# A change to a kernel

A Trainium2 kernel in raw Bass. Each change is traced through the code before it is run; then its result is given, and at the end why.

## The inputs

From the reference program:

~~~python
kernel_name = 'mk_perceiver_d1_seqx_r8_bb6c4f'
~~~

The reference program's inputs, by name, type and shape:

~~~text
x: float32 [64, 32, 128]
ctx_1024: float32 [64, 257, 128]
L0_xattn_w1: float32 [128, 512]
L0_xattn_b1: float32 [512]
L0_xattn_w2: float32 [512, 128]
L0_xattn_b2: float32 [128]
L0_xattn_g1: float32 [128]
L0_xattn_beta1: float32 [128]
L0_xattn_g2: float32 [128]
L0_xattn_beta2: float32 [128]
L0_xattn_g3: float32 [128]
L0_xattn_beta3: float32 [128]
L0_attn_Wq: float32 [2, 128, 128]
L0_attn_Wk: float32 [2, 128, 128]
L0_attn_Wv: float32 [2, 128, 128]
L0_attn_Wb: float32 [2, 128, 8]
L0_attn_Wo: float32 [2, 128, 128]
L0_attn_onorm_w: float32 [2, 16]
L0_attn_norm1_w: float32 [2, 128]
L0_attn_norm2_w: float32 [2, 128]
L0_attn_Wg: float32 [2, 128, 704]
L0_attn_Wd: float32 [2, 352, 128]
L0_attn_final_norm_w: float32 [128]
L0_ffn_gate_w: float32 [32, 128]
L0_ffn_gate_bias: float32 [32]
L0_ffn_w_gate: float32 [32, 64, 128]
L0_ffn_w_up: float32 [32, 64, 128]
L0_ffn_w_down: float32 [32, 128, 64]
L0_ffn_sh_gate: float32 [128, 128]
L0_ffn_sh_up: float32 [128, 128]
L0_ffn_sh_down: float32 [128, 128]
~~~

## The kernel

This version passes the check below. Parts that the changes do not touch are left out, as marked.

~~~python
from contextlib import ExitStack
import concourse.bass as bass
from concourse import mybir
F32 = mybir.dt.float32
I32 = mybir.dt.int32
BF16 = mybir.dt.bfloat16
ALU = mybir.AluOpType
ACT = mybir.ActivationFunctionType
AX = mybir.AxisListType
P = 128
D = 128
NJ = 16
GT = 4
GW = GT * D
NU = 2
IT = NJ // (GT * NU)
NA, S = 4, 32
KEYS = 257
FFC = 4
L = 2
H, DK = 8, 16
NG = NJ // GT
B32 = 32
NB = GT * H
SYS = NB * B32
LEVELS = (2, 4, 8, 16)
QKVB = 3 * D + H
INTER = 352
IC = [(0, 128), (128, 128), (256, 96)]
E = 32
EI = 64
NPAIR = E // 2
NGRP = 8
TOPG = 4
SCALE_ATT = float(D) ** -0.5
EPS_LN, EPS_RMS = 1e-5, 1e-6
NEG = -1e30
RSQRT_MAGIC = float(0x5F3759DF)
REPLACED = -3e38
ROUTE_SCALE = 2.5
G1, BE1, G2, BE2, G3, BE3, B2, FINALW = range(8)
C_N1, C_N2, C_ON, C_B1 = 0, L, 2 * L, 3 * L
C_G1, C_G2 = 3 * L + FFC, 3 * L + FFC + 2
class Steps:
    def __init__(self, eng, sem):
        self.eng, self.sem, self.n = eng, sem, 0
    def counted(self, ins):
        ins.then_inc(self.sem, 1)
        self.n += 1
        return self.n
    def reached(self, n):
        self.eng.wait_ge(self.sem, n)
    def after(self, ins):
        self.reached(self.counted(ins))
    def end(self):
        self.eng.sem_clear(self.sem)
def need(eng, sem, it, k, per=NU):
    eng.wait_ge(sem, it * per + (k + 1))
def merge(main, side):
    steps, put = [], 0
    for n, step in enumerate(main):
        steps.append(step)
        upto = len(side) * (n + 1) // (len(main) - 3)
        while put < min(upto, len(side)):
            steps.append(side[put])
            put += 1
    return steps
def schedule():
    def prep(l, pr):
        kinds = (["ln"] if l == 0 else []) + ["n1", "tr", "pj0", "pj1", "sq", "rs", "kq", "kt0", "kt1"]
        return [(k, l, pr) for k in kinds]
    def solve(l, pr):
        kinds = ["gram0", "gram1", "gram2", "gram3", "xt"]
        for lv in range(len(LEVELS)):
            kinds += [f"y{lv}", f"z{lv}"]
        return [(k, l, pr) for k in kinds + ["u0", "w", "u1", "o", "onorm"]]
    def out(l, pr):
        kinds = ["otr", "wo", "n2", "mtr", "gu0", "gu1", "gu2", "down"] + (["fin"] if l == L - 1 else [])
        return [(k, l, pr) for k in kinds]
    steps = prep(0, 0)
    steps += merge(solve(0, 0), prep(0, 1))
    steps += merge(solve(0, 1), out(0, 0) + prep(1, 0))
    steps += merge(solve(1, 0), out(0, 1) + prep(1, 1))
    steps += merge(solve(1, 1), out(1, 0))
    return steps + out(1, 1)
STEPS = schedule()
def perceiver(nc, x, ctx_t, ctx_z, ctx_last, rows, cols, w1, w2, wqkvb, wo, wgu, wd, gate_t, gate_bias,
              we_gate, we_up, we_down, sh_gate, sh_up, sh_down, ident_in, causal_in, spread_in, before_in, out):
    with ExitStack() as stack:
        def sb(name, shape, dt=F32):
            return stack.enter_context(nc.sbuf_tensor(name, shape, dt))
        def sem(name):
            return stack.enter_context(nc.semaphore(name))
        psum = stack.enter_context(nc.psum_tensor("psum", [P, 8 * 512], F32))
        banks = [psum[:, i * 512:(i + 1) * 512] for i in range(8)]
        ident = sb("ident", [P, P])
        causal = sb("causal", [P, S])
        spread = sb("spread", [96, NPAIR * P], BF16)
        before = sb("before", [P, NGRP * NGRP])
        rowv = sb("rowv", [P, 8, D])
        colv = sb("colv", [P, 3 * L + FFC + 4])
        gb1s = sb("gb1s", [P, 2])
        gbias = sb("gbias", [P, E])
        w1_sb = sb("w1_sb", [P, FFC * P])
        w2_sb = sb("w2_sb", [P, FFC, D])
        wqkvb_sb = sb("wqkvb_sb", [P, L, QKVB])
        wo_sb = sb("wo_sb", [P, L, D])
        wgu_sb = sb("wgu_sb", [P, L, 2 * INTER])
        wd_sb = sb("wd_sb", [P, L, 3, D])
        gate_sb = sb("gate_sb", [P, E])
        weg_sb = sb("weg_sb", [P, NPAIR + 1, P])
        weu_sb = sb("weu_sb", [P, NPAIR + 1, P])
        wed_sb = sb("wed_sb", [P, NPAIR + 1, D])
        neg_half, eps_ln, eps_rms = sb("neg_half", [P, 64]), sb("eps_ln", [P, 64]), sb("eps_rms", [P, 64])
        XA = sb("XA", [P, NJ * D])
        x_mid = nc.dram_tensor("x_mid", (P, NJ * D), F32, kind="Internal").ap()
        X = sb("X", [P, NJ * D])
        R = sb("R", [P, NJ * D])
        zlast = sb("zlast", [P, NJ * D])
        NRING = 8
        arena = sb("arena", [P, NRING * (NA * KEYS + 2 * NA * D)])
        zt_ring = arena[:, 0:NRING * NA * KEYS].rearrange("p (n c) -> p n c", n=NRING)
        z_ring = arena[:, NRING * NA * KEYS:].rearrange("p (n c) -> p n c", n=NRING)
        yr = [sb(f"yr{u}", [P, 2 * GT, D]) for u in range(NU)]
        y = [yr[u][:, 0:GT, :] for u in range(NU)]
        yn = [sb(f"yn{u}", [P, GT, D]) for u in range(NU)]
        r = [yr[u][:, GT:2 * GT, :] for u in range(NU)]
        yT = [sb(f"yT{u}", [P, GW]) for u in range(NU)]
# ... lines 129 to 143 left out
        NT = NU * GT
# ... lines 145 to 155 left out
        act_o = sb("act_o", [P, 2 * GW])
        def carve(flat):
            at = [0]
            def take(shape, parts=P, dt=F32):
# ... lines 160 to 165 left out
                if dt is not F32:
                    piece = piece.bitcast(dt)
                if len(shape) == 1:
                    return piece
                names = "abc"[:len(shape)]
                return piece.rearrange(f"p ({' '.join(names)}) -> p {' '.join(names)}",
                                       **{k: v for k, v in zip(names, shape)})
            return take
        take = carve(arena[:, :])
        BQ = [take((2 * GW,)) for g in range(NG)]
        KT = [[take((GW,)) for par in range(2)] for g in range(NG)]
        VB = [take((GW,)) for g in range(NG)]
        TT = [take((SYS,)) for k in range(NU)]
        NL = [take((SYS,)) for k in range(NU)]
        BD = [take((SYS,)) for k in range(NU)]
        XX = BQ
        OFF = [mid[:, k * 2 * SYS:(k + 1) * 2 * SYS] for k in range(NU)]
        YS = [zlast[:, k * GW:(k + 1) * GW] for k in range(NU)]
        UU = [zlast[:, (NU + k) * GW:(NU + k + 1) * GW] for k in range(NU)]
        take = carve(sb("small", [P, 192])[:, :])
        eye32, strict, causal1, pairs = take((B32,)), take((B32,)), take((B32,)), take((B32 // 2,))
        lower = [take((B32 // 2,)) for s in LEVELS]
        head_of = [take((1,)) for par in range(2)]
        NH = GT * 2 * H
        hsum, hve, hrs = (t[:, :, :].rearrange("p j k -> p (j k)") for t in (s1[0], s1[1], p1[0]))
        hm = [qkv[u].rearrange("p j c -> p (j c)").rearrange("p (c n) -> p c n", c=3) for u in range(NU)]
        take = carve(pc[:, :, :].rearrange("p n c -> p (n c)"))
        sg = take((NT, E))
        sc, msk, rep, comb = take((NT, E)), take((NT, E)), take((NT, E)), take((NT, E))
        gs = take((4, NT * NGRP))
        gmask = take((NT * NGRP,))
        pmx, pmn = take((NT * NGRP, 2)), take((NT * NGRP, 2))
        top8 = take((NT, 8))
        den, share = take((NT,)), take((NT,))
        take = carve(pcT[:, :, :].rearrange("p n c -> p (n c)"))
        cmp1, cmp2 = take((NT * NGRP, NGRP)), take((NT * NGRP, NGRP))
        take = carve(arena[:, :])
        cf = [take((GW,), E) for u in range(NU)]
        c3 = [take((GW,), 3 * E, BF16) for u in range(NU)]
        cmid = [take((GW,), E, BF16) for u in range(NU)]
        act_g = [act_o[:, u * GW:(u + 1) * GW] for u in range(NU)]
        scrap = [sb(f"scrap{u}", [P, 1]) for u in range(NU)]
        scrap2 = [sb(f"scrap2{u}", [P, 1]) for u in range(NU)]
        act_gu = [hT[u][:, 0, :] for u in range(NU)]
        act_a = [hT[u][:, 1, :] for u in range(NU)]
        x_in, const_in, zlast_in, w_in = sem("x_in"), sem("const_in"), sem("zlast_in"), sem("w_in")
        ring_in = [sem(f"ring_in{i}") for i in range(NRING)]
        consts_made, gb1s_made = sem("consts_made"), sem("gb1s_made")
        dve_steps, pool_steps = sem("dve_steps"), sem("pool_steps")
        a_var, a_rstd, a_norm, a_scaled = sem("a_var"), sem("a_rstd"), sem("a_norm"), sem("a_scaled")
        a_y, a_tr, a_yT = sem("a_y"), sem("a_tr"), sem("a_yT")
        sa_scores, sa_shift, sa_exp, sa_pT, sa_out = (sem("sa_scores"), sem("sa_shift"), sem("sa_exp"),
                                                      sem("sa_pT"), sem("sa_out"))
        ca_scores, ca_max, ca_exp, ca_tr, ca_pT, ca_out = (sem("ca_scores"), sem("ca_max"), sem("ca_exp"),
                                                           sem("ca_tr"), sem("ca_pT"), sem("ca_out"))
        ff_up, ff_h, ff_out, ff_res = sem("ff_up"), sem("ff_h"), sem("ff_out"), sem("ff_res")
        x_done, x_out, x_home, masks_made, d_steps = sem("x_done"), sem("x_out"), sem("x_home"), sem("masks_made"), sem("d_steps")
        d_var, d_rstd = sem("d_var"), sem("d_rstd")
        (q_r, q_ss, q_rr, q_h, q_tr, q_hT, q_proj, q_silu, q_sq, q_beta, q_vb, q_k, q_kb, k_tr, k_qtr, k_btr, k_kt, k_bq,
         k_bk) = map(sem, (
             "q_r", "q_ss", "q_rr", "q_h", "q_tr", "q_hT", "q_proj", "q_silu", "q_sq", "q_beta", "q_vb", "q_k", "q_kb",
             "k_tr", "k_qtr", "k_btr", "k_kt", "k_bq", "k_bk"))
        def slots(name):
            return [sem(f"{name}_{k}") for k in range(NU)]
        (g_mm, g_diag, g_off, s_eye, s_x, s_ymm, s_y, s_zmm, s_u0mm, s_u0, s_wmm, s_v1, s_u1mm, s_u1, s_omm, s_osq) = map(
            slots, ("g_mm", "g_diag", "g_off", "s_eye", "s_x", "s_ymm", "s_y", "s_zmm", "s_u0mm", "s_u0", "s_wmm",
                    "s_v1", "s_u1mm", "s_u1", "s_omm", "s_osq"))
        (o_n, o_tr, o_oT, o_wo, r1_ready, m_ss, m_rr, m_h, m_tr, m_hT, m_gu, m_silu, m_a, m_out, r2_ready, f_ss,
         f_rr) = map(sem, (
             "o_n", "o_tr", "o_oT", "o_wo", "r1_ready", "m_ss", "m_rr", "m_h", "m_tr", "m_hT", "m_gu", "m_silu", "m_a",
             "m_out", "r2_ready", "f_ss", "f_rr"))
        e_var, e_rstd, e_h, e_tr, e_hT, e_log, e_sig, e_comb, e_ctr, e_c3, e_mid, e_cf = (
            sem("e_var"), sem("e_rstd"), sem("e_h"), sem("e_tr"), sem("e_hT"), sem("e_log"), sem("e_sig"),
            sem("e_comb"), sem("e_ctr"), sem("e_c3"), sem("e_mid"), sem("e_cf"))
        x_gate, x_silu, x_gu, x_a, x_down = sem("x_gate"), sem("x_silu"), sem("x_gu"), sem("x_a"), sem("x_down")
        e_acc, e_otr, e_xo = sem("e_acc"), sem("e_otr"), sem("e_xo")
        out_done = [sem(f"out_done{u}") for u in range(NU)]
        consts = [(ident, ident_in), (causal, causal_in), (before, before_in),
                  (colv, cols)]
        N_CONST = 16 * (len(consts) + 1 + 1)
        weights = [(w1_sb, w1), (w2_sb, w2), (spread[:, :].bitcast(mybir.dt.uint16), spread_in), (wqkvb_sb, wqkvb), (wo_sb, wo), (wgu_sb, wgu), (wd_sb, wd),
                   (gate_sb, gate_t), (weg_sb, we_gate), (weu_sb, we_up), (wed_sb, we_down)]
        shared = [(weg_sb, sh_gate), (weu_sb, sh_up), (wed_sb, sh_down)]
        N_WEIGHT = 16 * (len(weights) + len(shared))
        def whole(t):
            if isinstance(t, bass.AP):
                return t
            return t[:, :] if len(t.shape) == 2 else t[:, :, :] if len(t.shape) == 3 else t[:, :, :, :]
        def tile_of(t, it, u, jj):
            return t[:, bass.ds(it * (NU * GW) + (u * GW + jj * D), D)]
        def group_of(t, it, u):
            return t[:, bass.ds(it * (NU * GW) + u * GW, GW)]
        def bc(ap, shape):
            return ap.to_broadcast(shape)
        def gcols(t, g):
            return t[:, g * GW:(g + 1) * GW]
        def even_blocks(t, s):
            return t.rearrange("p (b t s) -> p b t s", t=2, s=s)[:, :, 0, :]
        def system(n):
            half, hp, t2, par = n // 16, n // 4 % 4, n // 2 % 2, n % 2
            return half * 2 + t2, hp * 2 + par
        def head_cols(n):
            t, h = system(n)
            return slice(t * D + h * DK, t * D + (h + 1) * DK)
        block = stack.enter_context(nc.Block())
        @block.sync
        def _(sp):
# ... lines 273 to 277 left out
            def load_ctx(half):
                for n in range(NRING):
                    if half > 0:
                        sp.wait_ge(ca_out, (half - 1) * NT + n + 1)
                    sp.dma_start(zt_ring[:, n, :], ctx_t[half * NRING + n]).then_inc(ring_in[n], 16)
                    sp.dma_start(z_ring[:, n, :], ctx_z[half * NRING + n]).then_inc(ring_in[n], 16)
# ... lines 284 to 293 left out
            for it in range(IT):
                sp.wait_ge(x_done, (it + 1) * NU)
                half = slice(it * NU * GW, (it + 1) * NU * GW)
                sp.dma_start(x_mid[:, half], XA[:, half]).then_inc(x_out, 16)
            sp.wait_ge(x_out, 16 * IT)
            for a in range(NA):
                tb, t0 = a // 2, 16 * (a % 2)
                for s2 in range(2):
                    p0 = tb * 64 + s2 * B32 + t0
                    sp.dma_start(X[p0:p0 + NJ, :].rearrange("j (t d) -> j t d", d=D),
                                 x_mid[a * S + s2:(a + 1) * S:2, :].rearrange("t (j d) -> j t d", d=D)).then_inc(x_home, 16)
            for it in range(IT):
                for u in range(NU):
# ... lines 307 to 318 left out
        def _(pe):
            def transposes(bank, src, u, ready):
                for jj in range(GT):
                    last = pe.transpose(bank[:, jj * D:(jj + 1) * D], src[u][:, jj, :], ident[:, :])
                last.then_inc(ready, 1)
            pe.wait_ge(const_in, N_CONST)
            with pe.Fori(0, IT) as it:
# ... lines 326 to 345 left out
                for u in range(NU):
                    need(pe, a_norm, it, u, per=2 * NU)
                    transposes(banks[6 + u], yn, u, a_tr)
                def scores(n):
                    u, jj = divmod(n, GT)
                    need(pe, a_yT, it, NU + u, per=3 * NU)
                    pe.wait_ge(ring_in[n], 32 * it + 32)
                    for a in range(NA):
                        last = pe.matmul(banks[n % 2][a * S:a * S + S, 0:KEYS],
                                         yT[u][:, jj * D + a * S:jj * D + a * S + S],
                                         zt_ring[:, n, a * KEYS:(a + 1) * KEYS], start=True, stop=True)
                    last.then_inc(ca_scores, 1)
                def turn(n):
                    need(pe, ca_exp, it, n, per=NT)
                    for c in range(2):
                        last = pe.transpose(banks[2 + n % 2][:, c * P:(c + 1) * P], pc[:, n, c * P:(c + 1) * P],
                                            ident[:, :])
                    last.then_inc(ca_tr, 1)
                def attend(n):
                    u, jj = divmod(n, GT)
                    need(pe, ca_pT, it, n, per=NT)
                    for a in range(NA):
                        for c in range(2):
                            last = pe.matmul(banks[4 + u][a * S:a * S + S, jj * D:(jj + 1) * D],
                                             pcT[:, n, c * P + a * S:c * P + a * S + S],
                                             z_ring[:, n, (c * NA + a) * D:(c * NA + a + 1) * D],
                                             start=(c == 0), stop=(c == 1))
                    last.then_inc(ca_out, 1)
# ... lines 374 to 380 left out
                for u in range(NU):
                    need(pe, a_norm, it, NU + u, per=2 * NU)
                    transposes(banks[6 + u], yn, u, a_tr)
                pe.wait_ge(w_in, N_WEIGHT)
                for u in range(NU):
# ... lines 386 to 398 left out
            def solve_y(k, lv, g):
                s = LEVELS[lv]
                for n in range(NB):
                    for c in range(4):
                        rows_ = slice(c * B32, (c + 1) * B32)
                        sys_ = slice(n * B32, (n + 1) * B32)
                        last = pe.matmul(
                            banks[4 + 2 * k][rows_, n * DK:(n + 1) * DK].rearrange("p (b s) -> p b s", s=s),
                            NL[k][rows_, sys_], even_blocks(XX[g][rows_, sys_], s), start=True, stop=True)
                return last
            def solve_z(k):
                for n in range(NB):
                    for c in range(4):
                        rows_ = slice(c * B32, (c + 1) * B32)
                        last = pe.matmul(banks[5 + 2 * k][rows_, n * DK:(n + 1) * DK],
                                         TT[k][rows_, n * B32:(n + 1) * B32],
                                         YS[k][rows_, n * DK:(n + 1) * DK], start=True, stop=True)
                return last
# ... lines 417 to 431 left out
            def blocks(bank, lhs, rhs, pairs_, fresh=None):
                for n in range(NB):
                    for c, (row, col) in enumerate(pairs_):
                        first = True if fresh is None else fresh and n == 0
                        last = pe.matmul(bank[col * B32:(col + 1) * B32, head_cols(n)],
                                         lhs[row * B32:(row + 1) * B32, n], rhs[row * B32:(row + 1) * B32, head_cols(n)],
                                         start=first, stop=True, skip_group_check=fresh is not None)
                return last
            def by_pair(bank, jj):
                return bank[:, jj * D:(jj + 1) * D].rearrange("p (s b q) -> p b s q", s=2, b=2)
            def of_systems(t):
                return t.rearrange("p (n q) -> p n q", q=B32)
            for kind, l, pr in STEPS:
                pi = l * 2 + pr
                for u in range(NU):
                    g = pr * NU + u
                    i = l * NG + g
                    b0, b1 = banks[2 * u], banks[2 * u + 1]
                    s0, s1_ = banks[4 + 2 * u], banks[5 + 2 * u]
                    if kind == "tr":
                        pe.wait_ge(q_h, i + 1)
                        if i >= NU:
                            pe.wait_ge(k_bk, i - NU + 1)
                        transposes(b0, yn, u, q_tr)
                    elif kind in ("pj0", "pj1"):
                        part = int(kind[2])
# ... lines 458 to 480 left out
                    elif kind[:4] == "gram":
                        q = int(kind[4])
                        if q == 0:
                            pe.wait_ge(k_bk, i + 1)
                            if i >= NU:
                                pe.wait_ge(o_n, i - NU + 1)
                        else:
                            pe.wait_ge(g_off[u], pi * 4 + q)
                        gram(u, g, q).then_inc(g_mm[u], 1)
                    elif kind[0] == "y":
                        lv = int(kind[1])
                        pe.wait_ge(s_x[u], pi * 5 + lv + 1)
                        if lv == 0:
                            pe.wait_ge(g_off[u], pi * 4 + 4)
                        solve_y(u, lv, g).then_inc(s_ymm[u], 1)
                    elif kind[0] == "z":
                        lv = int(kind[1])
                        pe.wait_ge(s_y[u], pi * 4 + lv + 1)
                        solve_z(u).then_inc(s_zmm[u], 1)
                    elif kind == "u0":
                        pe.wait_ge(s_x[u], pi * 5 + 5)
                        pe.wait_ge(q_vb, i + 1)
                        blocks(s0, of_systems(TT[u]), VB[g], ((0, 0), (1, 1))).then_inc(s_u0mm[u], 1)
                    elif kind == "w":
                        pe.wait_ge(s_u0[u], pi + 1)
                        off = OFF[u].rearrange("p (n c q) -> p n c q", c=2, q=B32)
                        blocks(s0, off[:, :, 1, :], UU[u], ((0, 2), (1, 3)), fresh=True)
                        blocks(s1_, off[:, :, 0, :], UU[u], ((0, 2), (1, 3))).then_inc(s_wmm[u], 1)
                        blocks(s0, of_systems(BD[u]), UU[u], ((0, 0), (1, 1)))
                    elif kind == "u1":
                        pe.wait_ge(s_v1[u], pi + 1)
                        for n in range(NB):
                            for c in (2, 3):
                                rows_ = slice(c * B32, (c + 1) * B32)
                                last = pe.matmul(s1_[rows_, head_cols(n)], TT[u][rows_, n * B32:(n + 1) * B32],
                                                 YS[u][rows_, head_cols(n)], start=True, stop=True)
                        last.then_inc(s_u1mm[u], 1)
                    elif kind == "o":
                        pe.wait_ge(s_u1[u], pi + 1)
                        blocks(s0, of_systems(BD[u]), UU[u], ((2, 2), (3, 3)), fresh=False).then_inc(s_omm[u], 1)
                    elif kind == "otr":
                        pe.wait_ge(o_n, i + 1)
                        pe.wait_ge(k_bk, min(i + NU + 1, L * NG))
                        if i >= NU:
                            pe.wait_ge(r2_ready, i - NU + 1)
                        transposes(b0, yn, u, o_tr)
                    elif kind == "wo":
                        pe.wait_ge(o_oT, i + 1)
                        for jj in range(GT):
                            last = pe.matmul(b1[:, jj * D:(jj + 1) * D], yT[u][:, jj * D:(jj + 1) * D], wo_sb[:, l, :],
                                             start=True, stop=True)
                        last.then_inc(o_wo, 1)
                    elif kind == "mtr":
                        pe.wait_ge(m_h, i + 1)
                        transposes(b0, yn, u, m_tr)
                    elif kind[:2] == "gu":
                        c = int(kind[2])
                        f0, fn = IC[c]
                        if c == 0:
                            pe.wait_ge(m_hT, i + 1)
                        else:
                            pe.wait_ge(m_silu, 3 * pi * NU + (c - 1) * NU + u + 1)
                        pe.matmul(b0[0:fn, :], wgu_sb[:, l, f0:f0 + fn], yT[u][:, :], start=True, stop=True)
                        if c > 0:
                            pe.wait_ge(m_a, 3 * pi * NU + (c - 1) * NU + u + 1)
                        pe.matmul(b1[0:fn, :], wgu_sb[:, l, INTER + f0:INTER + f0 + fn], yT[u][:, :],
                                  start=True, stop=True).then_inc(m_gu, 1)
                    elif kind == "down":
                        pe.wait_ge(m_a, 3 * pi * NU + 2 * NU + u + 1)
                        for jj in range(GT):
                            for c, (f0, fn) in enumerate(IC):
                                last = pe.matmul(b0[:, jj * D:(jj + 1) * D], hm[u][0:fn, c, jj * D:(jj + 1) * D],
                                                 wd_sb[0:fn, l, c, :], start=(c == 0), stop=(c == 2))
                        last.then_inc(m_out, 1)
            with pe.Fori(0, IT) as it:
                for u in range(NU):
                    need(pe, e_h, it, u)
                    transposes(banks[4 * u], yn, u, e_tr)
                for u in range(NU):
                    need(pe, e_hT, it, u)
# ... lines 561 to 564 left out
                def gate_up(p, u):
                    n = (p + 1) * NU + u
                    if n >= NU:
                        need(pe, x_a, it, n - NU, per=(NPAIR + 1) * NU)
                    w = p % (NPAIR + 1)
                    pe.matmul(banks[4 * u][:, :], weg_sb[:, w, :], yT[u][:, :], start=True, stop=True)
                    last = pe.matmul(banks[4 * u + 1][:, :], weu_sb[:, w, :], yT[u][:, :], start=True, stop=True)
                    if p >= 0:
                        last = pe.matmul(banks[4 * u + 2][:, :], spread[:, p * P:(p + 1) * P], c3[u][:, :],
                                         start=True, stop=True)
                    last.then_inc(x_gate, 1)
                def down(p, u):
                    n = (p + 1) * NU + u
                    need(pe, x_a, it, n, per=(NPAIR + 1) * NU)
                    pe.matmul(banks[4 * u + 3][:, :], wed_sb[:, p % (NPAIR + 1), :], act_a[u][:, :],
                              start=(p == -1), stop=(p == NPAIR - 1), skip_group_check=True).then_inc(x_down, 1)
# ... lines 581 to 590 left out
                order = [(p, u) for p in range(NPAIR) for u in range(NU)]
                for n in range(len(order) + NU):
                    if n < len(order):
                        if n < NU:
                            need(pe, e_c3, it, n)
# ... lines 596 to 605 left out
        def _(act):
            def copy(out_, in_, scale=1.0):
                return act.activation(out_, in_, ACT.Copy, scale=scale)
# ... lines 609 to 616 left out
                    need(act, sa_shift, it, u)
                    act.activation(p1[u][:, :, :], s1[u][:, :, :], ACT.Exp, scale=SCALE_ATT).then_inc(sa_exp, 1)
                for u in range(NU):
                    need(act, a_tr, it, NU + u, per=3 * NU)
                    act.activation(yT[u][:, :], banks[6 + u][:, :], ACT.Identity, bias=gb1s[:, 1:2],
                                   scale=gb1s[:, 0:1]).then_inc(a_yT, 1)
                for n in range(NT):
                    need(act, ca_max, it, n, per=NT)
                    act.activation(pc[:, n, :], banks[n % 2][:, 0:KEYS], ACT.Exp, bias=nmax[:, n:n + 1],
                                   accum_out=rsum[:, n:n + 1]).then_inc(ca_exp, 1)
                for u in range(NU):
                    need(act, a_tr, it, 2 * NU + u, per=3 * NU)
                    act.activation(yT[u][:, :], banks[6 + u][:, :], ACT.Identity, bias=colv[:, C_G2 + 1:C_G2 + 2],
                                   scale=colv[:, C_G2:C_G2 + 1]).then_inc(a_yT, 1)
                for u in range(NU):
                    for c in range(FFC):
                        need(act, ff_up, it, u * FFC + c, per=NU * FFC)
                        act.activation(hT[u][:, c, :], banks[2 * u + c % 2][:, :], ACT.Relu,
                                       bias=colv[:, C_B1 + c:C_B1 + c + 1]).then_inc(ff_h, 1)
            def squares(src, u, done):
                for jj in range(GT):
                    last = act.activation(act_g[u][:, jj * D:(jj + 1) * D], src[:, jj * D:(jj + 1) * D], ACT.Square,
                                          scale=float(D) ** -0.5, accum_out=ss[u][:, jj:jj + 1])
                last.then_inc(done, 1)
            act.wait_ge(masks_made, 1)
            for kind, l, pr in STEPS:
                pi = l * 2 + pr
                for u in range(NU):
                    g = pr * NU + u
                    i = l * NG + g
                    b0, b1 = banks[2 * u], banks[2 * u + 1]
                    s0, s1_ = banks[4 + 2 * u], banks[5 + 2 * u]
                    if kind == "n1":
                        if l == 0:
                            act.wait_ge(q_r, i + 1)
                        else:
                            act.wait_ge(r2_ready, i - NG + 1)
                        squares(gcols(R, g), u, q_ss)
                    elif kind == "tr":
                        act.wait_ge(q_tr, i + 1)
                        copy(yT[u][:, :], b0, colv[:, C_N1 + l:C_N1 + l + 1]).then_inc(q_hT, 1)
                    elif kind in ("pj0", "pj1"):
                        part = int(kind[2])
                        act.wait_ge(q_proj, pi * 4 + part * 2 + u + 1)
                        if part == 0 and i >= NU:
                            act.wait_ge(q_vb, i - NU + 1)
                        both = psum[:, 2 * u * 512:(2 * u + 2) * 512].rearrange("p (j c) -> p j c", j=2)
                        act.activation(qkv[u][:, part * 2:part * 2 + 2, :], both[:, :, 0:3 * D], ACT.Silu)
                        act.activation(th[u][:, part * 2:part * 2 + 2, :], both[:, :, 3 * D:QKVB], ACT.Tanh,
                                       scale=0.5).then_inc(q_silu, 1)
                    elif kind == "sq":
                        act.wait_ge(q_silu, pi * 4 + 2 + u + 1)
                        act.activation(sq[u].rearrange("p (j c) -> p j c", j=GT), qkv[u][:, :, 0:2 * D],
                                       ACT.Square).then_inc(q_sq, 1)
                    elif kind == "kt0":
                        act.wait_ge(k_tr, i + 1)
                        for par in range(2):
                            last = copy(KT[g][par], b0, head_of[par])
                        last.then_inc(k_kt, 1)
                        act.wait_ge(k_qtr, i + 1)
                        copy(BQ[g].rearrange("p (n c q) -> p n c q", c=2, q=B32)[:, :, 1, :],
                             b1.rearrange("p (n q) -> p n q", q=B32)).then_inc(k_bq, 1)
                    elif kind == "kt1":
                        act.wait_ge(k_btr, i + 1)
                        copy(BQ[g].rearrange("p (n c q) -> p n c q", c=2, q=B32)[:, :, 0, :],
                             b0.rearrange("p (n q) -> p n q", q=B32)).then_inc(k_bk, 1)
                    elif kind[:4] == "gram":
                        q = int(kind[4])
                        if q == 0:
                            copy(TT[u].rearrange("p (n q) -> p n q", q=B32),
                                 bc(eye32.unsqueeze(1), [P, NB, B32])).then_inc(s_eye[u], 1)
                        act.wait_ge(g_diag[u], pi * 4 + q + 1)
                        n0 = q * 8
                        copy(OFF[u][0:64, n0 * 64:(n0 + 8) * 64].rearrange("p (n c) -> p n c", c=64),
                             psum[0:64, (4 + 2 * u) * 512:(6 + 2 * u) * 512].rearrange("p (n c) -> p n c", c=D)[:, :, 64:128]
# ... lines 692 to 707 left out
                    elif kind == "n2":
                        act.wait_ge(r1_ready, i + 1)
                        squares(gcols(R, g), u, m_ss)
                    elif kind == "mtr":
                        act.wait_ge(m_tr, i + 1)
                        copy(yT[u][:, :], b0, colv[:, C_N2 + l:C_N2 + l + 1]).then_inc(m_hT, 1)
                    elif kind[:2] == "gu":
# ... lines 715 to 717 left out
                        if c > 0:
                            act.wait_ge(m_a, 3 * pi * NU + (c - 1) * NU + u + 1)
                        act.activation(act_g[u][0:fn, :], b0[0:fn, :], ACT.Silu).then_inc(m_silu, 1)
                    elif kind == "fin":
                        act.wait_ge(r2_ready, i + 1)
                        squares(gcols(R, g), u, f_ss)
            for u in range(NU):
                copy(scrap2[u][:, 0:1], colv[:, 0:1]).then_inc(out_done[u], 16)
# ... lines 726 to 756 left out
        def _(pool):
# ... lines 758 to 762 left out
            def rsqrt(st, u, src, n, eps, done):
                v = ve[u][:, 0:n]
                st.after(pool.tensor_tensor(v, src, eps[:, 0:n], ALU.add))
                pool.tensor_tensor(rstd[u][:, 0:n], v, neg_half[:, 0:n], ALU.pow).then_inc(done, 1)
            def affine(u, g, b, st, done):
                g_ = bc(rowv[:, g:g + 1, :], [P, GT, D])
                b_ = bc(rowv[:, b:b + 1, :], [P, GT, D])
                st.after(pool.tensor_tensor(r[u][:, :, :], yn[u][:, :, :], g_, ALU.mult))
                pool.tensor_tensor(y[u][:, :, :], r[u][:, :, :], b_, ALU.add).then_inc(done, 1)
            with pool.Fori(0, IT) as it:
# ... lines 773 to 793 left out
            st = Steps(pool, pool_steps)
            for kind, l, pr in STEPS:
                for u in range(NU):
                    g = pr * NU + u
                    i = l * NG + g
                    if kind == "ln":
                        pool.wait_ge(d_var, i + 1)
# ... lines 801 to 813 left out
                    elif kind == "fin":
                        pool.wait_ge(f_ss, i - NG + 1)
                        rsqrt(st, u, ss[u][:, 0:GT], GT, eps_rms, f_rr)
            st.end()
# ... lines 818 to 824 left out
        def _(dve):
            def stats(st, src, u, done):
                for jj in range(GT):
                    last = dve.bn_stats(stat[u][:, jj, :], src(jj))
                st.after(last)
                for jj in range(GT):
                    last = dve.bn_aggr(mv[u][:, jj, :], stat[u][:, jj, :])
                last.then_inc(done, 1)
            def normed(src, dst, u):
                for jj in range(GT):
                    last = dve.tensor_scalar(dst(jj), src(jj), mv[u][:, jj, 0:1], rstd[u][:, jj:jj + 1],
                                             ALU.subtract, ALU.mult)
                return last
            def rms_scaled(dst, src, u):
                return dve.tensor_tensor(dst, src.rearrange("p (j c) -> p j c", j=GT),
                                         bc(rstd[u][:, 0:GT].unsqueeze(2), [P, GT, D]), ALU.mult)
            def head_rsqrt(st, n):
                v, g, w = hve[:, 0:n], hrs[:, 0:n], hsum[:, 0:n]
                st.after(dve.tensor_scalar(v, w, EPS_RMS, None, ALU.add))
                st.after(dve.tensor_scalar(g.bitcast(I32), v.bitcast(I32), -0.5, RSQRT_MAGIC, ALU.mult, ALU.add))
                for _ in range(3):
                    st.after(dve.tensor_tensor(w, g, v, ALU.mult))
                    st.after(dve.scalar_tensor_tensor(out=w, in0=w, scalar=-0.5, in1=g, op0=ALU.mult, op1=ALU.mult))
                    st.after(dve.scalar_tensor_tensor(out=g, in0=w, scalar=1.5, in1=g, op0=ALU.add, op1=ALU.mult))
            dve.wait_ge(x_in, 16)
            dve.wait_ge(const_in, N_CONST)
            with dve.Fori(0, IT) as it:
                st = Steps(dve, dve_steps)
                X_ = [lambda jj, u=u: tile_of(XA, it, u, jj) for u in range(NU)]
                y_ = [lambda jj, u=u: y[u][:, jj, :] for u in range(NU)]
                yn_ = [lambda jj, u=u: yn[u][:, jj, :] for u in range(NU)]
                r_ = [lambda jj, u=u: r[u][:, jj, :] for u in range(NU)]
                for u in range(NU):
# ... lines 858 to 885 left out
                def row_max(n):
                    need(dve, ca_scores, it, n, per=NT)
                    dve.tensor_reduce(nmax[:, n:n + 1], banks[n % 2][:, 0:KEYS], AX.X, ALU.max,
                                      negate=True).then_inc(ca_max, 1)
                def keep_turned(n):
                    need(dve, ca_tr, it, n, per=NT)
                    dve.tensor_copy(pcT[:, n, :], banks[2 + n % 2][:, 0:2 * P]).then_inc(ca_pT, 1)
                def cross_residual(u):
# ... lines 894 to 896 left out
                    for jj in range(GT):
                        n = u * GT + jj
                        last = dve.scalar_tensor_tensor(out=yn[u][:, jj, :], in0=tile_of(zlast, it, u, jj),
                                                        scalar=pc[:, n, KEYS - 1:KEYS],
                                                        in1=banks[4 + u][:, jj * D:(jj + 1) * D],
                                                        op0=ALU.mult, op1=ALU.add)
                    st.after(last)
                    for jj in range(GT):
                        n = u * GT + jj
                        last = dve.scalar_tensor_tensor(out=r[u][:, jj, :], in0=yn[u][:, jj, :],
                                                        scalar=rinv[:, n:n + 1], in1=y[u][:, jj, :],
                                                        op0=ALU.mult, op1=ALU.add)
# ... lines 909 to 922 left out
                for u in range(NU):
                    need(dve, ff_out, it, u)
                    need(dve, ff_res, it, u)
                    st.after(dve.tensor_tensor(yn[u][:, :, :], banks[4 + u][:, :].rearrange("p (j c) -> p j c", j=GT),
                                               r[u][:, :, :], ALU.add))
                    stats(st, yn_[u], u, a_var)
# ... lines 929 to 932 left out
                for u in range(NU):
                    st.reached(done[u])
                    done[u] = st.counted(dve.tensor_tensor(yn[u][:, :, :], yn[u][:, :, :],
                                                           bc(rowv[:, G3:G3 + 1, :], [P, GT, D]), ALU.mult))
                for u in range(NU):
                    need(dve, a_scaled, it, 2 * NU + u, per=3 * NU)
                    st.reached(done[u])
                    dve.tensor_tensor(group_of(XA, it, u), group_of(XA, it, u),
                                      yn[u][:, :, :].rearrange("p j c -> p (j c)"), ALU.add).then_inc(x_done, 1)
                st.end()
            st = Steps(dve, d_steps)
            st.after(dve.tensor_reduce(eye32, ident[:, :].rearrange("p (c k) -> p k c", k=B32), AX.X, ALU.add))
            dve.tensor_scalar(strict, causal[:, :], -1.0, None, ALU.is_lt)
            dve.tensor_copy(pairs, eye32.rearrange("p (b t) -> p b t", t=2)[:, :, 0])
            for par in range(2):
                dve.tensor_reduce(head_of[par], eye32[:, par * DK:(par + 1) * DK], AX.X, ALU.add)
            for n, s in enumerate(LEVELS):
                st.after(dve.tensor_reduce(hsum[:, 0:B32 // 2 // s],
                                           eye32.rearrange("p (b t s) -> p b t s", t=2, s=s)[:, :, 1, :], AX.X, ALU.add))
                st.after(dve.tensor_copy(lower[n].rearrange("p (b s) -> p b s", s=s),
                                         bc(hsum[:, 0:B32 // 2 // s].unsqueeze(2), [P, B32 // 2 // s, s])))
            dve.tensor_tensor(causal1, strict, eye32, ALU.add).then_inc(masks_made, 1)
            dve.wait_ge(masks_made, 1)
            dve.wait_ge(x_home, 16 * 2 * NA)
            for kind, l, pr in STEPS:
                pi = l * 2 + pr
                if kind == "rs":
                    head_rsqrt(st, NU * NH)
# ... lines 961 to 968 left out
                for u in range(NU):
                    g = pr * NU + u
                    i = l * NG + g
                    b0, b1 = banks[2 * u], banks[2 * u + 1]
                    s0, s1_ = banks[4 + 2 * u], banks[5 + 2 * u]
                    if kind == "ln":
                        stats(st, lambda jj: gcols(X, g)[:, jj * D:(jj + 1) * D], u, d_var)
                        dve.wait_ge(d_rstd, i + 1)
                        normed(lambda jj: gcols(X, g)[:, jj * D:(jj + 1) * D],
                               lambda jj: gcols(R, g)[:, jj * D:(jj + 1) * D], u).then_inc(q_r, 1)
                    elif kind == "n1":
                        dve.wait_ge(q_rr, i + 1)
                        if l == 0:
                            dve.wait_ge(q_r, i + 1)
                        rms_scaled(yn[u][:, :, :], gcols(R, g), u).then_inc(q_h, 1)
                    elif kind == "sq":
                        dve.wait_ge(q_silu, pi * 4 + 2 + u + 1)
# ... lines 986 to 998 left out
                    elif kind[:4] == "gram":
# ... lines 1000 to 1002 left out
                        mine = slice(q * 8 * B32, (q + 1) * 8 * B32)
                        for c, (dst, mask) in enumerate(((NL[u], strict), (BD[u], causal1))):
                            last = dve.tensor_tensor(dst[:, mine].rearrange("p (n q) -> p n q", q=B32), four[:, :, c, :],
                                                     bc(mask.unsqueeze(1), [P, 8, B32]), ALU.mult)
# ... lines 1007 to 1014 left out
                    elif kind[0] == "z":
                        lv = int(kind[1])
                        s = LEVELS[lv]
                        dve.wait_ge(s_zmm[u], pi * 4 + lv + 1)
                        x4 = XX[g].rearrange("p (n b t s) -> p n b t s", n=NB, t=2, s=s)[:, :, :, 0, :]
                        shape = [P, NB, B32 // 2 // s, s]
                        st.after(dve.copy_predicated(
                            x4, bc(lower[lv].bitcast(I32).rearrange("p (b s) -> p b s", s=s).unsqueeze(1), shape),
                            s1_.rearrange("p (n b s) -> p n b s", n=NB, s=s)))
                        dve.transpose(TT[u], XX[g]).then_inc(s_x[u], 1)
                    elif kind == "w":
                        dve.wait_ge(s_wmm[u], pi + 1)
                        dve.tensor_tensor(YS[u][64:128, :], s1_[64:128, :], VB[g][64:128, :], ALU.add).then_inc(s_v1[u], 1)
                    elif kind == "onorm":
                        dve.tensor_tensor(yn[u][:, :, :].rearrange("p j (h e) -> p (j h) e", e=DK),
                                          s0.rearrange("p (h e) -> p h e", e=DK),
                                          bc(hrs[:, u * NB:(u + 1) * NB].unsqueeze(2), [P, NB, DK]),
                                          ALU.mult).then_inc(o_n, 1)
                    elif kind == "wo":
                        dve.wait_ge(o_wo, i + 1)
                        dve.tensor_tensor(gcols(R, g), b1, gcols(R, g), ALU.add).then_inc(r1_ready, 1)
                    elif kind == "n2":
                        dve.wait_ge(m_rr, i + 1)
                        rms_scaled(yn[u][:, :, :], gcols(R, g), u).then_inc(m_h, 1)
                    elif kind[:2] == "gu":
                        c = int(kind[2])
                        fn = IC[c][1]
                        dve.wait_ge(m_silu, 3 * pi * NU + c * NU + u + 1)
                        dve.tensor_tensor(hm[u][0:fn, c, :], b1[0:fn, :], act_g[u][0:fn, :], ALU.mult).then_inc(m_a, 1)
                    elif kind == "down":
                        dve.wait_ge(m_out, i + 1)
                        dve.tensor_tensor(gcols(R, g), b0, gcols(R, g), ALU.add).then_inc(r2_ready, 1)
                    elif kind == "fin":
                        dve.wait_ge(f_rr, i - NG + 1)
                        st.after(rms_scaled(yn[u][:, :, :], gcols(R, g), u))
                        st.after(dve.tensor_tensor(yn[u][:, :, :], yn[u][:, :, :],
                                                   bc(rowv[:, FINALW:FINALW + 1, :], [P, GT, D]), ALU.mult))
                        st.after(dve.tensor_tensor(gcols(X, g), gcols(X, g),
                                                   yn[u][:, :, :].rearrange("p j c -> p (j c)"), ALU.add))
            with dve.Fori(0, IT) as it:
                X_ = [lambda jj, u=u: tile_of(X, it, u, jj) for u in range(NU)]
                yn_ = [lambda jj, u=u: yn[u][:, jj, :] for u in range(NU)]
                st = Steps(dve, dve_steps)
                for u in range(NU):
                    stats(st, X_[u], u, e_var)
                for u in range(NU):
                    need(dve, e_rstd, it, u)
                    normed(X_[u], yn_[u], u).then_inc(e_h, 1)
                need(dve, e_sig, it, NU - 1)
                tt = dve.tensor_tensor
                st.after(tt(sc[:, :, :], sg[:, :, :], bc(gbias[:, :].unsqueeze(1), [P, NT, E]), ALU.add))
                pair = sc[:, :, :].rearrange("p j (g c k) -> p (j g) c k", g=NGRP, c=2)
                tt(pmx[:, :, :], pair[:, :, :, 0], pair[:, :, :, 1], ALU.max)
                st.after(tt(pmn[:, :, :], pair[:, :, :, 0], pair[:, :, :, 1], ALU.min))
                tt(gs[:, 0, :], pmx[:, :, 0], pmx[:, :, 1], ALU.max)
                tt(gs[:, 1, :], pmx[:, :, 0], pmx[:, :, 1], ALU.min)
                st.after(tt(gs[:, 2, :], pmn[:, :, 0], pmn[:, :, 1], ALU.max))
                st.after(tt(gs[:, 3, :], gs[:, 1, :], gs[:, 2, :], ALU.max))
                st.after(tt(gs[:, 1, :], gs[:, 0, :], gs[:, 3, :], ALU.add))
                sums = gs[:, 1, :].rearrange("p (j g) -> p j g", j=NT)
                mine = bc(sums.unsqueeze(3), [P, NT, NGRP, NGRP])
                other = bc(sums.unsqueeze(2), [P, NT, NGRP, NGRP])
                tt(cmp1[:, :, :].rearrange("p (j g) o -> p j g o", j=NT), other, mine, ALU.is_gt)
                st.after(tt(cmp2[:, :, :].rearrange("p (j g) o -> p j g o", j=NT), other, mine, ALU.is_equal))
                c1 = cmp1[:, :, :].rearrange("p (j g) o -> p j (g o)", j=NT)
                c2 = cmp2[:, :, :].rearrange("p (j g) o -> p j (g o)", j=NT)
                st.after(tt(c2, c2, bc(before[:, :].unsqueeze(1), [P, NT, NGRP * NGRP]), ALU.mult))
                st.after(tt(c1, c1, c2, ALU.add))
                st.after(dve.tensor_reduce(gs[:, 2, :], cmp1[:, :, :],
                                           AX.X, ALU.add))
                st.after(dve.tensor_scalar(gmask[:, :], gs[:, 2, :], TOPG - 0.5, None, ALU.is_lt))
                four = msk[:, :, :].rearrange("p j (g k) -> p (j g) k", g=NGRP)
                st.after(tt(four, sc[:, :, :].rearrange("p j (g k) -> p (j g) k", g=NGRP),
                            bc(gmask[:, :].unsqueeze(2), [P, NT * NGRP, E // NGRP]), ALU.mult))
                for u in range(NU):
                    need(dve, x_silu, it, u, per=(NPAIR + 1) * NU)
# ... lines 1091 to 1131 left out
    def tr(w):
        return np.ascontiguousarray(w.T)
    def chunks(w, n):
        return w.reshape(n, P, -1).transpose(1, 0, 2)
# ... lines 1136 to 1173 left out
    before = (g[None, :] < g[:, None]).astype(np.float32).reshape(1, NGRP * NGRP)
    o["before"] = np.repeat(before, P, axis=0)
    return {k_: np.ascontiguousarray(v) for k_, v in o.items()}
_ORDER = ["x", "ctx_t", "ctx_z", "ctx_last", "rows", "cols", "w1", "w2", "wqkvb", "wo", "wgu", "wd", "gate_t",
          "gate_bias", "we_gate", "we_up", "we_down", "sh_gate", "sh_up", "sh_down", "ident", "causal", "spread",
          "before"]
def kernel(**inputs):
# ... lines 1181 to 1187 left out
    for name in _ORDER:
        arr = laid[name]
        arrays[f"in_{name}"] = arr
        args.append(nc.dram_tensor(f"in_{name}", arr.shape, _mybir.dt.from_np(arr.dtype), kind="ExternalInput").ap())
    args.append(nc.dram_tensor("out_0", (P, NJ * D), _mybir.dt.float32, kind="ExternalOutput").ap())
# ... lines 1193 to 1197 left out
~~~

## The check

Each version is built for the chip and then run in the instruction-level simulator with its race detector on. The run must end, and the outputs must be finite and agree with the reference within bounds. A version can fail by a data race, a semaphore race, a deadlock, NaN or inf, wrong values, a read of memory that it has not written, or a refusal by the build. The simulator fills memory that was never written with NaN and refuses most reads of bytes that still belong to an earlier tile.

## Change 1, to the kernel above

~~~diff
--- before.py
+++ after.py
@@ -56,15 +56,6 @@
         self.eng.sem_clear(self.sem)
 def need(eng, sem, it, k, per=NU):
     eng.wait_ge(sem, it * per + (k + 1))
-def merge(main, side):
-    steps, put = [], 0
-    for n, step in enumerate(main):
-        steps.append(step)
-        upto = len(side) * (n + 1) // (len(main) - 3)
-        while put < min(upto, len(side)):
-            steps.append(side[put])
-            put += 1
-    return steps
 def schedule():
     def prep(l, pr):
         kinds = (["ln"] if l == 0 else []) + ["n1", "tr", "pj0", "pj1", "sq", "rs", "kq", "kt0", "kt1"]
@@ -77,12 +68,11 @@
     def out(l, pr):
         kinds = ["otr", "wo", "n2", "mtr", "gu0", "gu1", "gu2", "down"] + (["fin"] if l == L - 1 else [])
         return [(k, l, pr) for k in kinds]
-    steps = prep(0, 0)
-    steps += merge(solve(0, 0), prep(0, 1))
-    steps += merge(solve(0, 1), out(0, 0) + prep(1, 0))
-    steps += merge(solve(1, 0), out(0, 1) + prep(1, 1))
-    steps += merge(solve(1, 1), out(1, 0))
-    return steps + out(1, 1)
+    steps = []
+    for l in range(L):
+        for pr in range(2):
+            steps += prep(l, pr) + solve(l, pr) + out(l, pr)
+    return steps
 STEPS = schedule()
 def perceiver(nc, x, ctx_t, ctx_z, ctx_last, rows, cols, w1, w2, wqkvb, wo, wgu, wd, gate_t, gate_bias,
               we_gate, we_up, we_down, sh_gate, sh_up, sh_down, ident_in, causal_in, spread_in, before_in, out):
@@ -219,7 +209,7 @@
         ca_scores, ca_max, ca_exp, ca_tr, ca_pT, ca_out = (sem("ca_scores"), sem("ca_max"), sem("ca_exp"),
                                                            sem("ca_tr"), sem("ca_pT"), sem("ca_out"))
         ff_up, ff_h, ff_out, ff_res = sem("ff_up"), sem("ff_h"), sem("ff_out"), sem("ff_res")
-        x_done, x_out, x_home, masks_made, d_steps = sem("x_done"), sem("x_out"), sem("x_home"), sem("masks_made"), sem("d_steps")
+        x_fin, x_done, x_out, x_home, masks_made, d_steps = sem("x_fin"), sem("x_done"), sem("x_out"), sem("x_home"), sem("masks_made"), sem("d_steps")
         d_var, d_rstd = sem("d_var"), sem("d_rstd")
         (q_r, q_ss, q_rr, q_h, q_tr, q_hT, q_proj, q_silu, q_sq, q_beta, q_vb, q_k, q_kb, k_tr, k_qtr, k_btr, k_kt, k_bq,
          k_bk) = map(sem, (
@@ -520,7 +510,7 @@
                         blocks(s0, of_systems(BD[u]), UU[u], ((2, 2), (3, 3)), fresh=False).then_inc(s_omm[u], 1)
                     elif kind == "otr":
                         pe.wait_ge(o_n, i + 1)
-                        pe.wait_ge(k_bk, min(i + NU + 1, L * NG))
+                        pe.wait_ge(k_bk, i + 1)
                         if i >= NU:
                             pe.wait_ge(r2_ready, i - NU + 1)
                         transposes(b0, yn, u, o_tr)
@@ -651,6 +641,9 @@
                             act.wait_ge(q_r, i + 1)
                         else:
                             act.wait_ge(r2_ready, i - NG + 1)
+                            act.wait_ge(m_a, 3 * NU * (2 + pr))
+                            if pr > 0:
+                                act.wait_ge(x_fin, NU)
                         squares(gcols(R, g), u, q_ss)
                     elif kind == "tr":
                         act.wait_ge(q_tr, i + 1)
@@ -1049,8 +1042,9 @@
                         st.after(rms_scaled(yn[u][:, :, :], gcols(R, g), u))
                         st.after(dve.tensor_tensor(yn[u][:, :, :], yn[u][:, :, :],
                                                    bc(rowv[:, FINALW:FINALW + 1, :], [P, GT, D]), ALU.mult))
-                        st.after(dve.tensor_tensor(gcols(X, g), gcols(X, g),
-                                                   yn[u][:, :, :].rearrange("p j c -> p (j c)"), ALU.add))
+                        dve.tensor_tensor(gcols(X, g), gcols(X, g), yn[u][:, :, :].rearrange("p j c -> p (j c)"),
+                                          ALU.add).then_inc(x_fin, 1)
+                        dve.wait_ge(x_fin, i - NG + 1)
             with dve.Fori(0, IT) as it:
                 X_ = [lambda jj, u=u: tile_of(X, it, u, jj) for u in range(NU)]
                 yn_ = [lambda jj, u=u: yn[u][:, jj, :] for u in range(NU)]
~~~

### Trace

**Step 1. The hunks.**
- `merge` is deleted.
- `schedule` now emits `prep(l, pr) + solve(l, pr) + out(l, pr)` for (0,0), (0,1), (1,0), (1,1). This touches every buffer shared by pairs, among them `yn`, `yT`, `qkv`/`hm`, `act_g`, `ss`, `rstd`, `TT`, `NL`, `BD`, `OFF`, and banks 0-7.
- A semaphore `x_fin` is added.
- PE `otr` waits `k_bk >= i + 1` instead of `min(i + NU + 1, L * NG)`.
- ACT `n1` at l=1 gains `m_a >= 3 * NU * (2 + pr)`, and for pr=1 also `x_fin >= NU`.
- DVE `fin` replaces the last `st.after` by an increment of `x_fin` and a wait for `i - NG + 1`.

**Step 2. The order and its counters.** With NG=4 and NU=2, the pairs have i = 0,1; 2,3; 4,5; 6,7 and pi = 0,1,2,3. The old schedule also emitted each kind in that pi order. Counts such as `pi * 4 + q + 1`, `pi * 5 + lv + 1` and `3 * pi * NU + c * NU + u + 1` therefore keep their meaning. All engines walk the same `STEPS`. `merge` has no remaining caller.

**Step 3. Does `otr` hang or run early?** At (0,0), u=0, the old wait was `k_bk >= 3`. The new order would never reach that, since k_bk 3 comes from `kt1` of (0,1), after this `otr` in PE order. The new wait is 1 for u=0 and 2 for u=1. For the last pair the waits are 7 and 8, and `kt1` brings the count to 8. The bank to protect is b0, read last by the ACT copy in `kt1` that increments `k_bk`. The b1 copy (`k_bq`) precedes it on ACT, a strict FIFO by the Trainium skill's PSUM page. The extra wait for the next pair has lost its purpose, because that prep now starts after `down`. Closed.

**Step 4. Banks 2u and 2u+1 at the next `tr`.** At (0,1), `tr` overwrites b0, which `down` of (0,0) gave to DVE. PE waits `q_h >= 3`, incremented by DVE's `rms_scaled` after the `down` addition. At (1,0), PE waits `q_h >= 5`. ACT's wait there is only `r2_ready >= 1`, so the order of b0's release rests on DVE alone: `down` of (0,1), then `n1`. Could the later DVE operation finish first? The DVE queue is in order, and its page gives a drain between operations; that drain makes no read-after-write safe by itself. Here an intervening chain settles the matter: DVE's `n1` waits `q_rr`, its increment follows, and the `down` addition is two or more operations back. For b1, the last read is the gu2 product, and `down` on PE already waited for its `m_a`. The remaining `k_bk >= i - NU + 1` waits are met by the earlier pair.

**Step 5. Solve banks.** `gram0` of (0,1) waits `o_n >= 1` for u=0 and 2 for u=1, and `onorm` was DVE's last read of s0. The `onorm` ACT part lies in lines left out. At the last pair it waits 5 and 6, both reached by (1,0). `TT[u]` is rewritten by ACT in gram0 without a wait in front. Is PE's `u1` still reading it? By then ACT has passed the former pair's `mtr`, whose `m_tr` follows `u1` in PE order, and matmuls complete in program order. No overlap is left.

**Step 6. `qkv` and `hm` share bytes.** `gu` of (0,0) writes `hm[u]`, PE `down` reads it, then ACT `pj0` of (0,1) writes `qkv[u]`. That write waits `q_proj`, incremented by PE matmuls after `down`. In the other direction, `gu` follows the same pair's prep and solve, so the q, k, v reads are over. `yT[u]` is likewise rewritten only after `q_tr`, which follows the gu matmuls.

**Step 7. `act_g` at `n1`.** `squares` writes `act_g[u]`, which DVE's gu2 product of the preceding pair reads.
- (0,1): ACT waits `q_r >= 3`, raised by DVE's `ln` after gu2 of (0,0).
- (1,0): `r2_ready >= 1` is old, raised in (0,0), and protects only `R`. The new `m_a >= 12` does the rest: pi 0 and 1 give 6 each, so both u of gu2 (0,1) are done.
- (1,1): `m_a >= 18`, which is three pairs. All 18 come before this point in DVE order.

Inside `out`, `n2` waits `r1_ready` and `fin` waits `r2_ready >= i + 1`, each later than the reads at risk. The new waits have reachable counts.

**Step 8. `ss`, `rstd` and `ve` between `fin` and `n1`.** At (1,1), ACT `squares` rewrites `ss[u]`, which Pool's `fin` rsqrt of (1,0) reads. Does anything order them? Pool increments `f_rr`, DVE `fin` waits for it, and then increments `x_fin`; ACT waits for 2, so both u are done. Pool's next write of `rstd[u]` should follow `q_ss` (its `n1` lines are left out), hence also DVE's `rms_scaled` read. At (1,0) no `fin` precedes, and `m_a >= 12` lies behind `m_h`, behind `m_rr`. `yn[u]` is written again by DVE after its own `x_fin` wait, and PE's `mtr` read ended before `m_out`.

**Step 9. Can `x_fin` hang or be ambiguous?** DVE increments at i=4,5,6,7 and waits 1,2,3,4. ACT waits 2 before `n1` of (1,1). For `fin` of (1,0), ACT supplies `f_ss` after `r2_ready` 5 and 6, Pool answers with `f_rr` 1 and 2, and all of that precedes `n1` (1,1) in each program. There is no cycle. Only DVE increments it and nothing printed clears it. Its last wait, 4, comes before the `Fori` whose bn_stats read `X`. The addition into X reads `yn` after `st.after`, so its data is complete. The declared semaphores sum to about 136 with the new one, against the 256 on the core, of which some are reserved.

**Step 10. Values and later phases.** `R` of each g is read in l=1 after its own l=0 `down`, with `r2_ready >= i - NG + 1`. `BQ`, `KT` and `VB` are per g, and the pair's solve is complete before l=1 writes them. `hsum`, `hve` and `hrs` are now used by one pair at a time. The last part is still `out(1, 1)`, so the expert loop sees the same neighbours. Arithmetic is unchanged.

**Step 11. Lines left out.** `gram`, the middle of prep on PE and DVE, the ACT tail of solve, and Pool's `n1`/`n2` are not printed. A wait there on a following pair could hang; the printed code shows only one such wait, in `otr`, and it was altered.

**Step 12. Weighing.** No printed wait lacks its producer, and no shared buffer is reused early. The riskiest new access is ACT's `squares` at l=1, over `act_g` and `ss` of the preceding pair; `act.wait_ge(m_a, 3 * NU * (2 + pr))` and `act.wait_ge(x_fin, NU)` close it. The forecast is a pass, with the residue of doubt on the lines left out.

Verdict before the run: it passes the check (chance of passing: 88 in 100).

### Result

The version passed the check. It also gave the right result on a Trainium2 chip.

## Why change 1 passed

A near version failed with a data race:

~~~text
RaceCondition: Single-core race (core 0)
WRITE(act_o) without proper synchronization with prior op READ(act_o) which is DVE instruction #547, but this WRITE is only synchronized with DVE instructions through #546.
Prior Instruction I-15724 : DVE TensorTensor wait:S[m_silu]>=11 out=[dt.float32@pc_set+1024:[[2056, 96], [1, 512]]] in=[dt.float32@psum_set+512:[[4096, 96], [1, 512]], dt.float32@act_o_set:[[1024, 96], [1, 512]]] op=AluOpType.mult  update:S[m_a]++1
[cut]
~~~

From that version to this one:

~~~diff
--- before.py
+++ after.py
@@ -210,5 +210,5 @@
                                                            sem("ca_tr"), sem("ca_pT"), sem("ca_out"))
         ff_up, ff_h, ff_out, ff_res = sem("ff_up"), sem("ff_h"), sem("ff_out"), sem("ff_res")
-        x_done, x_out, x_home, masks_made, d_steps = sem("x_done"), sem("x_out"), sem("x_home"), sem("masks_made"), sem("d_steps")
+        x_fin, x_done, x_out, x_home, masks_made, d_steps = sem("x_fin"), sem("x_done"), sem("x_out"), sem("x_home"), sem("masks_made"), sem("d_steps")
         d_var, d_rstd = sem("d_var"), sem("d_rstd")
         (q_r, q_ss, q_rr, q_h, q_tr, q_hT, q_proj, q_silu, q_sq, q_beta, q_vb, q_k, q_kb, k_tr, k_qtr, k_btr, k_kt, k_bq,
@@ -642,4 +642,7 @@
                         else:
                             act.wait_ge(r2_ready, i - NG + 1)
+                            act.wait_ge(m_a, 3 * NU * (2 + pr))
+                            if pr > 0:
+                                act.wait_ge(x_fin, NU)
                         squares(gcols(R, g), u, q_ss)
                     elif kind == "tr":
@@ -1040,6 +1043,7 @@
                         st.after(dve.tensor_tensor(yn[u][:, :, :], yn[u][:, :, :],
                                                    bc(rowv[:, FINALW:FINALW + 1, :], [P, GT, D]), ALU.mult))
-                        st.after(dve.tensor_tensor(gcols(X, g), gcols(X, g),
-                                                   yn[u][:, :, :].rearrange("p j c -> p (j c)"), ALU.add))
+                        dve.tensor_tensor(gcols(X, g), gcols(X, g), yn[u][:, :, :].rearrange("p j c -> p (j c)"),
+                                          ALU.add).then_inc(x_fin, 1)
+                        dve.wait_ge(x_fin, i - NG + 1)
             with dve.Fori(0, IT) as it:
                 X_ = [lambda jj, u=u: tile_of(X, it, u, jj) for u in range(NU)]
~~~

The weakest point is reuse of `act_g` by ACT's `squares` at `n1` in layer 1. In the serial schedule, `n1` of (1,0) directly follows `out(0, 1)`. Its old wait, `act.wait_ge(r2_ready, i - NG + 1)`, asks for 1 or 2. `down` of (0,0) supplied those, before the products of (0,1).

The message's DVE product waits for `m_silu` at 11 and covers 96 partitions. With pi=1, c=2, u=0 the code gives 6 + 4 + 0 + 1 = 11, and `IC[2]` has 96 rows: it is `gu2` of (0,1), reading `act_g[0]` in `act_o`. ACT's latest `m_a` wait, before its `gu2` Silu for u=1, is 10. That covers only `gu1`, u=1, the DVE instruction just before, which fits #546 against #547. The writer's text is cut, so `squares` of (1,0) is the likely writer.

`act.wait_ge(m_a, 3 * NU * (2 + pr))` demands 12 there, covering both `gu2` products, and 18 before `n1` of (1,1). In the merged kernel, `n1` of (1,0) followed `out(0, 0)`, and that of (1,1) followed `out(0, 1)`, so `r2_ready` at 1, 2 and 3, 4 came after the very products at risk.

The rule is from code and message: a write needs a wait that covers the buffer's last reader on another engine.

The trace in hindsight. The forecast was right. Step 7 decided it: it called `r2_ready >= 1` old, protecting only `R`, and gave the `act_g` protection to `m_a >= 12`, exactly where the near version failed. Recounts agree: `m_a` 12 and 18, `x_fin` 2, `otr` waits 1, 2, 7 and 8, and 136 semaphores. Step 4 reaches a true conclusion by two wrong statements: ACT's wait at (1,0) is not only `r2_ready >= 1`, since the same hunk adds `m_a >= 12`, and the `q_rr` chain does not cover the `down` addition of (0,1), because neither ACT wait does; the release of b0 rests on DVE order alone. Step 5 (ACT part of `onorm`) and step 8 (Pool's `n1`) leaned on left-out lines, and step 11 kept the doubt about hidden waits open. The pass settles that doubt: the run ended with no hang or race. No run of a version with the `m_a` wait but without the `x_fin` wait is shown.

To carry over. When interleaved stages of a hand-synchronised kernel are made serial, find the new last reader of each shared scratch buffer before each write. Check that the existing wait counts that reader, and not an earlier pair's.
